# Phase-A layer norm split over two statistics slots, with a reordered pipeline start and a reordered hand-over into attention

A Trainium2 kernel in raw Bass, reviewed for correctness before it was run.

## The reference

~~~python
import numpy as np
import jax
import jax.numpy as jnp
def _softmax(x, axis=-1):
    return jax.nn.softmax(x, axis=axis)
def _gelu(x):
    return jax.nn.gelu(x, approximate=True)
def _silu(x):
    return jax.nn.silu(x)
def _sigmoid(x):
    return jax.nn.sigmoid(x)
def _layernorm(x, axis=-1, eps=1e-05):
    m = jnp.mean(x, axis=axis, keepdims=True)
    v = jnp.var(x, axis=axis, keepdims=True)
    return (x - m) / jnp.sqrt(v + eps)
def _scatter_add(tgt, idx, src, axis=0):
    return tgt.at[idx].add(src)
def _segment_sum(src, seg, n):
    return jax.ops.segment_sum(src, seg, n)
kernel_name = 'mk_cond_seq_d2_seqx_r4_937145'
def setup_inputs(seed: int=0):
    np.random.seed(seed)
    _w = jnp.asarray
    def _rec_inputs():
        import jax
        import jax.numpy as jnp
        _rk = jax.random.key(seed)
        x = -0.0003482 + 1 * jax.random.normal(jax.random.fold_in(_rk, 1), (2, 1024, 288), jnp.float32)
        _lenS = 1024 - jax.random.randint(jax.random.fold_in(_rk, 7), (2,), 0, max(1, 1024 // 4) + 1, jnp.int32)
        _lenS2 = 1024 - jax.random.randint(jax.random.fold_in(_rk, 8), (2,), 0, max(1, 1024 // 4) + 1, jnp.int32)
        cond_1152 = 0.00257642 + 1.0011 * jax.random.normal(jax.random.fold_in(_rk, 11), (2, 288), jnp.float32)
        return (x, cond_1152)
    x, cond_1152 = _rec_inputs()
    def _L0_cond_setup():
        import jax, jax.numpy as jnp
        import numpy as np
        from jax.scipy.linalg import expm
        N, D, COND_DIM = (288, 64, 288)
        B, T = (16, 256)
        def _rotation(cond, W, b):
            v = jax.nn.silu(cond) @ W.T + b
            iu, ju = jnp.triu_indices(D, k=1)
            A = jnp.zeros((cond.shape[0], D, D), dtype=v.dtype)
            A = A.at[:, iu, ju].set(v).at[:, ju, iu].set(-v)
            return expm(A)
        key = jax.random.key(seed)
        k1, k2, k3, k4, k5 = jax.random.split(key, 5)
        x = jax.random.normal(k1, (B, T, N), dtype=jnp.float32)
        cond = jax.random.normal(k2, (B, COND_DIM), dtype=jnp.float32)
        P = jax.random.normal(k3, (N, D), dtype=jnp.float32)
        n_skew = D * (D - 1) // 2
        bound = 1.0 / np.sqrt(COND_DIM)
        W = jax.random.uniform(k4, (n_skew, COND_DIM), minval=-bound, maxval=bound, dtype=jnp.float32)
        b = jax.random.uniform(k5, (n_skew,), minval=-bound, maxval=bound, dtype=jnp.float32)
        return {'x': x, 'cond': cond, 'P': P, 'W': W, 'b': b}
    _L0_cond_all = _L0_cond_setup()
    _L0_cond_in = {k: v for k, v in _L0_cond_all.items() if k in ('P', 'W', 'b')}
    del _L0_cond_all
    def _L1_cond_setup():
        import jax, jax.numpy as jnp
        import numpy as np
        H = 288
        NH = 16
        HD = H // NH
        MLP = int(H * 4.0)
        EPS = 1e-06
        def _ln(z, scale=None):
            m = jnp.mean(z, axis=-1, keepdims=True)
            v = jnp.mean(jnp.square(z - m), axis=-1, keepdims=True)
            y = (z - m) * jax.lax.rsqrt(v + EPS)
            if scale is not None:
                y = y * scale
            return y
        key = jax.random.key(seed)
        ks = jax.random.split(key, 16)
        B, N = (16, 256)
        x = jax.random.normal(ks[0], (B, N, H), dtype=jnp.float32)
        c = jax.random.normal(ks[1], (B, H), dtype=jnp.float32)
        def xav(k, fan_in, fan_out):
            lim = np.sqrt(6.0 / (fan_in + fan_out))
            return jax.random.uniform(k, (fan_in, fan_out), jnp.float32, -lim, lim)
        w_mod = 0.02 * jax.random.normal(ks[2], (H, 6 * H), dtype=jnp.float32)
        b_mod = 0.02 * jax.random.normal(ks[3], (6 * H,), dtype=jnp.float32)
        w_qkv = xav(ks[4], H, 3 * H)
        b_qkv = jnp.zeros((3 * H,), jnp.float32)
        g_q = jnp.ones((HD,), jnp.float32)
        g_k = jnp.ones((HD,), jnp.float32)
        w_proj = xav(ks[5], H, H)
        b_proj = jnp.zeros((H,), jnp.float32)
        w1 = xav(ks[6], H, MLP)
        b1 = jnp.zeros((MLP,), jnp.float32)
        w2 = xav(ks[7], MLP, H)
        b2 = jnp.zeros((H,), jnp.float32)
        return dict(x=x, c=c, w_mod=w_mod, b_mod=b_mod, w_qkv=w_qkv, b_qkv=b_qkv, g_q=g_q, g_k=g_k, w_proj=w_proj, b_proj=b_proj, w1=w1, b1=b1, w2=w2, b2=b2)
    _L1_cond_all = _L1_cond_setup()
    _L1_cond_in = {k: v for k, v in _L1_cond_all.items() if k in ('w_mod', 'b_mod', 'w_qkv', 'b_qkv', 'g_q', 'g_k', 'w_proj', 'b_proj', 'w1', 'b1', 'w2', 'b2')}
    del _L1_cond_all
    return {'x': x, 'cond_1152': cond_1152, 'L0_cond_P': _L0_cond_in['P'], 'L0_cond_W': _L0_cond_in['W'], 'L0_cond_b': _L0_cond_in['b'], 'L1_cond_w_mod': _L1_cond_in['w_mod'], 'L1_cond_b_mod': _L1_cond_in['b_mod'], 'L1_cond_w_qkv': _L1_cond_in['w_qkv'], 'L1_cond_b_qkv': _L1_cond_in['b_qkv'], 'L1_cond_g_q': _L1_cond_in['g_q'], 'L1_cond_g_k': _L1_cond_in['g_k'], 'L1_cond_w_proj': _L1_cond_in['w_proj'], 'L1_cond_b_proj': _L1_cond_in['b_proj'], 'L1_cond_w1': _L1_cond_in['w1'], 'L1_cond_b1': _L1_cond_in['b1'], 'L1_cond_w2': _L1_cond_in['w2'], 'L1_cond_b2': _L1_cond_in['b2']}
def reference(x, cond_1152, L0_cond_P, L0_cond_W, L0_cond_b, L1_cond_w_mod, L1_cond_b_mod, L1_cond_w_qkv, L1_cond_b_qkv, L1_cond_g_q, L1_cond_g_k, L1_cond_w_proj, L1_cond_b_proj, L1_cond_w1, L1_cond_b1, L1_cond_w2, L1_cond_b2):
    import jax
    import jax.numpy as jnp
    def _L0_cond_ref(x, cond, P, W, b):
        import jax, jax.numpy as jnp
        import numpy as np
        from jax.scipy.linalg import expm
        N, D, COND_DIM = (288, 64, 288)
        B, T = (16, 256)
        def _rotation(cond, W, b):
            v = jax.nn.silu(cond) @ W.T + b
            iu, ju = jnp.triu_indices(D, k=1)
            A = jnp.zeros((cond.shape[0], D, D), dtype=v.dtype)
            A = A.at[:, iu, ju].set(v).at[:, ju, iu].set(-v)
            return expm(A)
        U, _ = jnp.linalg.qr(P)
        R = _rotation(cond, W, b)
        z = jnp.einsum('btn,nd->btd', x, U)
        z_rot = jnp.einsum('btd,bde->bte', z, R)
        x_rot = x + jnp.einsum('btd,nd->btn', z_rot - z, U)
        return x_rot
    def _L1_cond_ref(x, c, w_mod, b_mod, w_qkv, b_qkv, g_q, g_k, w_proj, b_proj, w1, b1, w2, b2):
        import jax, jax.numpy as jnp
        import numpy as np
        H = 288
        NH = 16
        HD = H // NH
        MLP = int(H * 4.0)
        EPS = 1e-06
        def _ln(z, scale=None):
            m = jnp.mean(z, axis=-1, keepdims=True)
            v = jnp.mean(jnp.square(z - m), axis=-1, keepdims=True)
            y = (z - m) * jax.lax.rsqrt(v + EPS)
            if scale is not None:
                y = y * scale
            return y
        B, N, _ = x.shape
        mod = jax.nn.swish(c) @ w_mod + b_mod
        sh_msa, sc_msa, g_msa, sh_mlp, sc_mlp, g_mlp = jnp.split(mod, 6, axis=1)
        xn = _ln(x) * (1 + sc_msa[:, None, :]) + sh_msa[:, None, :]
        qkv = xn @ w_qkv + b_qkv
        qkv = qkv.reshape(B, N, 3, NH, HD).transpose(2, 0, 3, 1, 4)
        q, k, v = (qkv[0], qkv[1], qkv[2])
        q = _ln(q, g_q)
        k = _ln(k, g_k)
        attn = jax.nn.softmax(jnp.einsum('bhqd,bhkd->bhqk', q, k) * HD ** (-0.5), axis=-1)
        o = jnp.einsum('bhqk,bhkd->bhqd', attn, v)
        o = o.transpose(0, 2, 1, 3).reshape(B, N, H) @ w_proj + b_proj
        x = x + g_msa[:, None, :] * o
        xn2 = _ln(x) * (1 + sc_mlp[:, None, :]) + sh_mlp[:, None, :]
        h = jax.nn.gelu(xn2 @ w1 + b1, approximate=True)
        x = x + g_mlp[:, None, :] * (h @ w2 + b2)
        return x
    x = _L0_cond_ref(x, cond_1152, L0_cond_P, L0_cond_W, L0_cond_b)
    x = _L1_cond_ref(x, cond_1152, L1_cond_w_mod, L1_cond_b_mod, L1_cond_w_qkv, L1_cond_b_qkv, L1_cond_g_q, L1_cond_g_k, L1_cond_w_proj, L1_cond_b_proj, L1_cond_w1, L1_cond_b1, L1_cond_w2, L1_cond_b2)
    return x
_drawn_inputs = setup_inputs
def setup_inputs(seed=0):
    import zlib
    import numpy as np
    out = dict(_drawn_inputs(seed))
    spreads = {'L1_cond_b_qkv': (0.0, 0.395),
     'L1_cond_g_q': (1.0, 0.6),
     'L1_cond_g_k': (1.0, 0.6),
     'L1_cond_b_proj': (0.0, 0.408),
     'L1_cond_b1': (0.0, 0.489),
     'L1_cond_b2': (0.0, 0.412)}
    factors = {'L1_cond_b_mod': 5.236}
    for name, (base, spread) in spreads.items():
        noise = np.random.default_rng([zlib.crc32(name.encode()), seed]).standard_normal(out[name].shape)
        drawn = base * np.exp(spread * noise) if base else spread * noise
        out[name] = jnp.asarray(drawn.astype(out[name].dtype))
    for name, factor in factors.items():
        out[name] = (out[name] * factor).astype(out[name].dtype)
    return out
~~~

## The kernel before

This version passed the check below.

Parts that the change does not touch are left out, as marked.

~~~python
from contextlib import ExitStack
import numpy as np
import concourse.bass as bass
from concourse import mybir
F32 = mybir.dt.float32
F16 = mybir.dt.float16
ALU = mybir.AluOpType
ACT = mybir.ActivationFunctionType
AX = mybir.AxisListType
B, T, H = 2, 1024, 288
D = 64
NH, HD = 16, 18
MLP = 4 * H
P128 = 128
TILES = T // P128
NT = B * TILES
KC = 96
NC = H // KC
HG = 4
GROUPS = B * NH // HG
GW = HG * HD
PARTS = 3
ROWS = 64
HP = HG // 2
PV_LAG = 2
EPS = 1e-6
SCORE_BOUND = 60.0
LAG = 8
SQUARINGS = 8
TAYLOR = 6
ROUNDS = SQUARINGS + TAYLOR
FF = MLP // P128
CH = 256
REM = H - 2 * P128
BIAS = slice(PARTS * REM, PARTS * REM + 2)
REM_ROWS = BIAS.stop
W_SCALE = 64.0
CHUNKS = B * T // CH
SH_MSA, SC_MSA, G_MSA, SH_MLP, SC_MLP, G_MLP = range(6)
T_AFTER = {9: 0, 12: 1}
O_AFTER = 3
# ... lines 42 to 54 left out
RING_PAIRS, RING_LEN = ring_units()
RING_AT = {p: (kind, n) for pair in RING_PAIRS for kind, n, p in pair}
def build(nc, x, x_t, cond_t, P, P_t, W_fold, b_fold, w_mod, b_mod_cols, b_mod, w_qkv, b_qkv, g_q, g_k,
          w_proj, b_proj, w1, b1_cols, w2, b2, out):
    with ExitStack() as ctx:
        def sb(name, shape, dt=F32):
            return ctx.enter_context(nc.sbuf_tensor(name, shape, dt))
        def sem(name):
            return ctx.enter_context(nc.semaphore(name))
        ps = ctx.enter_context(nc.psum_tensor("ps", [P128, 8, 512], F32))
        ident = sb("ident", [P128, P128])
        ident16 = sb("ident16", [P128, P128], F16)
        neg_half = sb("neg_half", [P128, 1])
        x_sb = sb("x_sb", [P128, NT, H])
        o_tok = sb("o_tok", [P128, GROUPS, TILES, GW])
        w_proj_sb = sb("w_proj_sb", [KC, NC, H])
        mod_cols = sb("mod_cols", [P128, 4, 3, B])
        gate = sb("gate", [P128, 2, B, H])
        gate_bias = sb("gate_bias", [P128, 2, B, H])
        b1_sb = sb("b1_sb", [P128, FF])
        stats = sb("stats", [P128, 6])
        mean_var = sb("mean_var", [P128, 2, 2])
        var_eps = sb("var_eps", [P128, 2])
        rstd = sb("rstd", [P128, 2])
        xn = sb("xn", [P128, H])
        x_cur = sb("x_cur", [P128, 2, H])
        eps_layer = sb("eps_layer", [P128, 1])
        eps_head = sb("eps_head", [P128, 1])
        wqkv_low = sb("wqkv_low", [P128, 2, 3 * H], F16)
        g_row = sb("g_row", [P128, H])
        qkn = sb("qkn", [P128, GROUPS, TILES, 2, HG, HD])
        v_all = sb("v_all", [P128, GROUPS, TILES, HG, HD])
        arena1 = sb("arena1", [P128, 8192])
        w_qkv_sb = arena1[:, 0:3 * 3 * H].rearrange("p (c n) -> p c n", c=3)
        z0_all = arena1[0:D, 2592:2592 + NT * P128].rearrange("p (t k) -> p t k", t=NT)
        xT = arena1[:, 4640:4640 + 2 * 3 * P128].rearrange("p (j c k) -> p j c k", j=2, c=3)
        xT_h = arena1[:, 5408:5792].bitcast(F16).rearrange("p (j c k) -> p j c k", j=2, c=3)
# ... lines 92 to 95 left out
        Y = arena1[0:D, 6976:6976 + B * H].rearrange("p (b f) -> p b f", b=B)
# ... lines 97 to 105 left out
        def c_mem(*shape):
            nonlocal c_at
            n = int(np.prod(shape))
            c_at += n
            names = "abc"[:len(shape)]
# ... lines 111 to 179 left out
        X = qk_mem[0:D, 256:768].rearrange("p (s m j) -> p s m j", s=2, m=4)
        FW = qk_mem[0:D, 768:896].rearrange("p (b j) -> p b j", b=B)
# ... lines 182 to 191 left out
        v_dram = nc.dram_tensor("v_scratch", [B, 4, 512], F32).ap()
# ... lines 193 to 276 left out
        ROW_TILES = B * NH * TILES
# ... lines 278 to 325 left out
        def _(pool):
# ... lines 327 to 336 left out
            select(ident[:, :], ALU.not_equal, 1.0, 0, [[-1, P128]], 1).then_inc(ident_ready, 1)
            pool.memset(neg_half[:, :], -0.5).then_inc(const_step, 1)
            n_const += 1
            pool.memset(eps_layer[:, :], EPS).then_inc(const_step, 1)
            pool.memset(eps_head[:, :], HD * EPS * W_SCALE ** 2).then_inc(const_step, 1)
            n_const += 2
            n_rs = 0
            def diagonal_rsqrt():
                nonlocal n_rs
                n_rs += 1
                pool.wait_ge(diag_ready, n_rs)
                pool.tensor_tensor(diag_rs[:, :], diag[:, :], neg_half[0:D, 0:1], ALU.pow).then_inc(diagrs_ready, 1)
            for c in range(8):
                if c == 5:
# ... lines 351 to 355 left out
                if c == 0:
                    pool.memset(silu[:, :, :], 0.0).then_inc(silu_step, 1)
                    pool.wait_ge(silu_step, 2)
                    pool.tensor_scalar(ex[:, :, :], ex[:, :, :], 1.0, None, ALU.add).then_inc(silu_step, 1)
            step(pool.memset(flip[:, :], 0.0))
            step(select(flip[:, :], ALU.not_equal, 1.0, -(D - 1), [[1, D]], 1))
# ... lines 362 to 376 left out
            for c in range(3):
# ... lines 378 to 381 left out
                pool.wait_ge(wscale, c + 1)
                pool.tensor_tensor(w, w, w_sum[0:rows, c, :].unsqueeze(2).broadcast_to([rows, 32, HD]), ALU.add).then_inc(wcen_ready, 1)
            for _ in range(2):
                diagonal_rsqrt()
            pool.wait_ge(fold_loaded, 16)
            pool.wait_ge(wf_loaded, 48)
            pool.tensor_tensor(fold_b, fold, bf[:, :].unsqueeze(1).broadcast_to([32, B, D]), ALU.add).then_inc(foldb_ready, 1)
            pool.wait_ge(foldb_ready, 1)
            for part, mask in ((v_up, fold_up), (v_low, fold_low)):
# ... lines 391 to 401 left out
            def split_wqkv(c):
# ... lines 403 to 406 left out
                if c < 2:
                    pool.tensor_tensor(wqkv_low[:, c, :], w, high, ALU.subtract).then_inc(wqkv_split, 1)
                else:
                    part_step(pool.tensor_tensor(bias_low[BIAS, :], w[BIAS, :], high[BIAS, :], ALU.subtract))
                    pool.tensor_tensor(high[REM:2 * REM, :], w[REM:2 * REM, :], high[REM:2 * REM, :], ALU.subtract).then_inc(wqkv_split, 1)
                pool.wait_ge(wqkv_split, c + 1)
            def join_bias():
                high = wqkv_high[BIAS, 2, :]
                part_step(pool.tensor_scalar(high, high, ident[BIAS, BIAS.start:BIAS.start + 1], None, ALU.mult))
                part_step(pool.tensor_scalar(bias_low[BIAS, :], bias_low[BIAS, :], ident[BIAS, BIAS.start + 1:BIAS.stop], None, ALU.mult))
                pool.tensor_tensor(high, high, bias_low[BIAS, :], ALU.add).then_inc(wqkv_split, 1)
                pool.wait_ge(wqkv_split, 4)
            pool.wait_ge(v_ready, 1)
# ... lines 420 to 423 left out
            diagonal_rsqrt()
            join_bias()
            pool.memset(xT_h[BIAS, :, 2, :], 1.0).then_inc(ones_set, 1)
            pool.wait_ge(ones_set, 1)
            for _ in range(2):
                diagonal_rsqrt()
            pool.wait_ge(gate_ready, 4)
            for r in range(2):
                for b in range(B):
                    pool.tensor_tensor(gate_bias[:, r, b, :], gate[:, r, b, :], bo_row[:, r, :], ALU.mult).then_inc(rows_ready, 1)
            def layer_rstd(n, j):
                pool.wait_ge(mv_ready, n + 1)
                pool.tensor_tensor(var_eps[:, 0:1], mean_var[:, 0, 1:2], eps_layer[:, :], ALU.add).then_inc(vareps_ready, 1)
                pool.wait_ge(vareps_ready, n + 1)
                pool.tensor_tensor(rstd[:, 0:1], var_eps[:, 0:1], neg_half[:, 0:1], ALU.pow).then_inc(rstd_ready, 1)
                pool.tensor_copy(x_sb[:, bass.ds(n, 1), :].rearrange("p t f -> p (t f)"), x_cur[:, j, :]).then_inc(xkept, 1)
            def low_part(n, j):
                low = slice(2 * REM, 3 * REM)
                pool.wait_ge(cast_ready, n + 1)
                pool.tensor_tensor(xT_l[:, j, :, :], xT[:, j, 0:2, :], xT_h[:, j, 0:2, :], ALU.subtract).then_inc(low_step, 1)
                pool.wait_ge(low_step, n + 1)
                pool.tensor_tensor(xT_h[low, j, 2, :], xT[low, j, 2, :], xT_h[low, j, 2, :], ALU.subtract).then_inc(low_ready, 1)
                pool.wait_ge(low_ready, n + 1)
            pool.wait_ge(flag_ready, 2)
            def step_a(n, j, batch):
                if batch[3] is not None:
                    layer_rstd(n + 3, 1 - j)
                if isinstance(n, int) and n == TILES + TILES - 3:
                    pool.wait_ge(v_kept, TILES)
                    for g in range(2):
                        copy_v(g, g)
                if batch[2] is not None:
                    low_part(n + 2, j)
                t = n - TILES * batch[0]
                k = qkn[:, 4 * batch[0]:4 * batch[0] + 4, bass.ds(t, 1), 1, :, :].rearrange("p g t h d -> p g (t h d)")
                pool.wait_ge(qkn_ready, 2 * n + 2)
                pool.tensor_tensor(k, k, g_row[:, :].rearrange("p (g f) -> p g f", g=4), ALU.mult).then_inc(kg_ready, 1)
            def copy_v(g, par):
                wait(pool, pv_done, 16 * g - 16)
                pool.tensor_copy(v_op[:, par, :, :, 0:HD].rearrange("p t h d -> p (t h) d"),
                                 v_all[:, bass.ds(g, 1), :, :, :].rearrange("p g t h d -> p (g t h d)")).then_inc(vop_ready, 1)
            pool.memset(v_op[:, :, :, :, HD:HD + 1], 1.0).then_inc(vop_set, 1)
            pool.memset(v_op[:, :, :, :, HD + 1:32], 0.0).then_inc(vop_set, 1)
            pool.memset(qk_split[:, :, :, :, PARTS * HD:ROWS], 0.0).then_inc(vop_set, 1)
            for n in range(3):
                layer_rstd(n, n % 2)
                if n > 0:
                    low_part(n - 1, n - 1)
            tiles_of(pool, step_a)
            pool.wait_ge(v_kept, NT)
            with pool.Fori(0, GROUPS // 2 - 1) as i:
                copy_v(2 * i + 2, 0)
                copy_v(2 * i + 3, 1)
            def c_inputs(n, j, b):
                t = n - TILES * b
# ... lines 479 to 482 left out
                pool.tensor_tensor(x_gb[:, j, :], x_sb[:, bass.ds(n, 1), :].rearrange("p t f -> p (t f)"),
                                   gate_bias[:, 0, b, :], ALU.add).then_inc(xgb_ready, 1)
            def c_rstd(n, j):
                pool.wait_ge(mv2_ready, n + 1)
                pool.tensor_tensor(var_eps[:, j:j + 1], mean_var[:, j, 1:2], eps_layer[:, :], ALU.add).then_inc(vareps2_ready, 1)
                pool.wait_ge(vareps2_ready, n + 1)
                pool.tensor_tensor(rstd[:, j:j + 1], var_eps[:, j:j + 1], neg_half[:, 0:1], ALU.pow).then_inc(rstd2_ready, 1)
            def c_out_residual(c_no, n, j, b):
                wait(pool, y_ready[j], c_no)
                pool.tensor_tensor(x_gb2[:, j, :], x_cur[:, j, :],
                                   gate_bias[:, 1, b, :], ALU.add).then_inc(xgb2_ready[j], 1)
            pool.wait_ge(o_ready, GROUPS)
            where_shifted(pool, lambda: pool.wait_ge(row_done, ROW_TILES))
# ... lines 496 to 499 left out
            def chunk_c(c_no, n0, b, b_next):
                if b_next is not None:
                    for j in range(2):
                        c_inputs(n0 + 2 + j, j, b_next)
                for j in range(2):
                    c_out_residual(c_no, n0 + j, j, b)
                if b_next is not None:
                    for j in range(2):
                        c_rstd(n0 + 2 + j, j)
            pairs_of(pool, chunk_c)
        @block.scalar
        def _(act):
# ... lines 512 to 549 left out
            for b in range(B):
                act.wait_ge(k_psum, 3 + b)
                act.activation(Y[:, b, :], ps[0:D, 5 + b, 0:H], ACT.Copy).then_inc(k_ready, 1)
            def fill_z(n, j):
                wait(act, rot_ready, n - 1)
                act.activation(z_slot[:, j, :], z0_all[:, bass.ds(n, 1), :].rearrange("p t k -> p (t k)"),
# ... lines 556 to 563 left out
                ins.then_inc(xT_ready, 1)
            def cast(n, j):
                act.wait_ge(xT_ready, n + 1)
                wait(act, qkv_psum, 3 * n - 3)
                act.activation(xT_h[:, j, 0:2, :], xT[:, j, 0:2, :], ACT.Copy)
                act.activation(xT_h[0:PARTS * REM, j, 2, :], xT[0:PARTS * REM, j, 2, :], ACT.Copy).then_inc(cast_ready, 1)
            act.wait_ge(z0_ready, NT // 2)
            for n in range(2):
                fill_z(n, n)
            act.wait_ge(modcol_ready, 10)
            for n in range(2):
                modulate(n, n, 0)
                cast(n, n)
            fill_z(2, 0)
            def step_a(n, j, batch):
                if batch[3] is not None:
                    fill_z(n + 3, 1 - j)
                act.wait_ge(qkv_psum, 3 * n + 2)
                wait(act, ssq_ready, n)
                act.activation(qk_sq, ps[:, 2 + 3 * j:4 + 3 * j, 0:H], ACT.Square).then_inc(sq_ready, 1)
                if batch[2] is not None:
                    modulate(n + 2, j, batch[2])
                act.wait_ge(ssq_ready, n + 1)
                wait(act, hrstd_ready, n)
                act.activation(head_sd, head_ssq, ACT.Sqrt, bias=eps_head[:, :]).then_inc(hsd_ready, 1)
                act.wait_ge(qkv_psum, 3 * n + 3)
                t = n - TILES * batch[0]
                act.activation(v_all[:, 4 * batch[0]:4 * batch[0] + 4, bass.ds(t, 1), :, :].rearrange("p g t h d -> p g (t h d)"),
                               ps[:, 4 + 3 * j, 0:H].rearrange("p (g f) -> p g f", g=4), ACT.Copy, scale=1.0 / W_SCALE).then_inc(v_kept, 1)
                if batch[2] is not None:
                    cast(n + 2, j)
            tiles_of(act, step_a)
# ... lines 596 to 631 left out
            def chunk_c(c_no, n0, b, b_next):
                for m in range(FF):
                    act.wait_ge(h_psum, FF * c_no + m + 1)
                    act.activation(hid[:, m, :], ps[:, 3 + m % 3, 0:CH], ACT.Gelu_apprx_tanh,
                                   scale=1.0 / W_SCALE, bias=b1_sb[:, m:m + 1]).then_inc(h_ready, 1)
                    if b_next is not None and m in (1, 4):
                        c_turn_o(n0 + 2 + (m == 4), int(m == 4))
                if b_next is not None:
                    for j in range(2):
                        c_turn_x(n0 + 2 + j, j, b_next)
            pairs_of(act, chunk_c)
        @block.tensor
        def _(pe):
            Z, M, N = ps[:, 0, :], ps[:, 1, :], ps[:, 2, :]
# ... lines 646 to 761 left out
            E = X[:, (ROUNDS - 1) % 2, :, :]
# ... lines 763 to 773 left out
            pe.wait_ge(k_ready, 4)
            def rotate(n, j, b):
                pe.wait_ge(zslot_ready, n + 1)
                wait(pe, xrot_ready, n)
                pe.matmul(ps[:, 0, 0:H], z_slot[:, j, :], Y[:, b, :], start=True, stop=True).then_inc(rot_ready, 1)
            def turn(n):
                pe.wait_ge(xn_ready, n + 1)
                wait(pe, xT_ready, n)
                for c in range(2):
                    pe.transpose(ps[:, 1, P128 * c:P128 * c + P128], xn[:, P128 * c:P128 * c + P128], ident[:, :])
                for g in range(PARTS):
                    mm = pe.matmul(ps[REM * g:REM * g + REM, 1, 2 * P128:3 * P128], xn[:, 2 * P128:H], ident[:, :],
                                   start=True, stop=True, tile_position=(0, REM * g))
                mm.then_inc(xT_psum, 1)
            def qkv(n, j, a):
                to, cols = ps[:, 2 + 3 * j + a, 0:H], slice(H * a, H * a + H)
                for c in range(2):
                    for i, (xs, w) in enumerate(((xT_h, wqkv_high), (xT_h, wqkv_low), (xT_l, wqkv_high))):
                        pe.matmul(to, xs[:, j, c, :], w[:, c, cols], start=(c == i == 0), stop=False)
                pe.matmul(to, xT_h[0:REM_ROWS, j, 2, :], wqkv_high[0:REM_ROWS, 2, cols], start=False, stop=True).then_inc(qkv_psum, 1)
            for n in range(3):
                rotate(n, n % 2, 0)
                if n < 2:
                    turn(n)
            pe.wait_ge(wqkv_split, 4)
            pe.wait_ge(ones_set, 1)
            def step_a(n, j, batch):
                pe.wait_ge(low_ready, n + 1)
                wait(pe, qkn_ready, 2 * n - 2)
                wait(pe, v_kept, n - 1)
                qkv(n, j, 0)
                qkv(n, j, 1)
                if batch[3] is not None:
                    rotate(n + 3, 1 - j, batch[3])
                if batch[2] is not None:
                    turn(n + 2)
                qkv(n, j, 2)
            tiles_of(pe, step_a)
            def bank(slot, a):
                return ps[:, 2 * slot + a, :]
            def slot_free(g, p, before, after):
                back = (p - 3) % RING_LEN
                while back not in RING_AT or back < p and (
                        RING_AT[back][0] == "O" and not before or RING_AT[back][0] == "T" and not after):
                    back = (back - 3) % RING_LEN
                kind, n = RING_AT[back]
# ... lines 820 to 861 left out
            def group_b(g, par, before, after):
                for v in range(16):
                    for kind, n, p in RING_PAIRS[v]:
                        if kind == "S":
                            slot_free(g, p, before, after)
                            scores(g, n, par, p % 3)
                        elif kind == "T" and after:
                            slot_free(g, p, before, after)
                            turn_qk(g + 1, n, p % 3)
                        elif kind == "O" and before:
                            slot_free(g, p, before, after)
                            turn_o(g - 1, p % 3)
                        if kind == "S" and n % 2 == 1:
                            if v >= PV_LAG:
                                weigh_v(g, v - PV_LAG, par)
                            elif before:
                                weigh_v(g - 1, 16 - PV_LAG + v, 1 - par)
            pe.wait_ge(vop_set, 3)
            pe.wait_ge(qkn_ready, 2 * NT - 2)
            for h in range(HP):
                turn_qk(0, h, h)
            pe.wait_ge(v_kept, NT)
            group_b(0, 0, False, True)
            with pe.Fori(0, GROUPS // 2 - 1) as i:
# ... lines 886 to 984 left out
        def _(dve):
            Z, M, N = ps[:, 0, :], ps[:, 1, :], ps[:, 2, :]
# ... lines 987 to 990 left out
            def read_diagonal():
                dve.tensor_tensor_reduce(out=junk[:, :], in0=Z[0:D, 0:D], in1=ident[0:D, 0:D], scale=1.0, scalar=0.0,
                                         op0=ALU.mult, op1=ALU.add, accum_out=diag[:, :]).then_inc(diag_ready, 1)
            def scale_r(j):
                dve.wait_ge(diagrs_ready, j + 1)
                wait(dve, w_ready, LAG * j)
                dve.tensor_scalar(R_half[:, :], Z[0:D, 0:D], diag_rs[:, 0:1], 0.5, ALU.mult, ALU.mult).then_inc(r_ready, 1)
            def z_step(k):
                dve.wait_ge(z_ready, k + 1)
                if k % LAG == LAG - 1:
                    read_diagonal()
                if k % LAG == 0 and k > 0:
                    scale_r(k // LAG - 1)
                if k == D - 1:
# ... lines 1005 to 1012 left out
            def m_step(k):
                dve.wait_ge(m_ready, k + 1)
                if k % LAG == 0:
                    dve.wait_ge(r_ready, k // LAG + 1)
                dve.tensor_scalar(signs[:, k:k + 1], M[0:D, k:k + 1], 0.0, -0.5, ALU.is_ge, ALU.add).then_inc(sign_step, 1)
                if k == D - 1:
                    return
                dve.wait_ge(sign_step, k + 1)
                dve.scalar_tensor_tensor(out=pivot_half[:, :], in0=M[0:D, k:k + 1], scalar=signs[:, k:k + 1],
                                         in1=R_half[:, k:k + 1], op0=ALU.mult, op1=ALU.add).then_inc(pivot_ready, 1)
                dve.scalar_tensor_tensor(out=w_row[:, k % 2, :], in0=M[0:D, 0:D], scalar=signs[:, k:k + 1], in1=R_half[:, :],
                                         op0=ALU.mult, op1=ALU.add).then_inc(w_ready, 1)
                dve.wait_ge(pivot_ready, k + 1)
                dve.reciprocal(pivot_rcp[:, :], pivot_half[:, :]).then_inc(prcp_ready, 1)
# ... lines 1027 to 1030 left out
            def weight_sum(c):
# ... lines 1032 to 1034 left out
                dve.tensor_reduce(w_sum[0:rows, c, :], w_qkv_sb[0:rows, c, 0:2 * H].rearrange("p (h d) -> p h d", d=HD), AX.X,
                                  ALU.add).then_inc(wsum_ready, 1)
            def modulation_columns():
                dve.wait_ge(modT_psum, 2)
                chunks = ((P128, slice(0, 2)), (PARTS * REM, slice(2, 3)))
                for s, (bank, row) in enumerate(((7, 0), (7, 32), (7, 96), (6, 0))):
                    for rows, cs in chunks:
                        src = ps[0:rows, bank, 0:3 * P128].rearrange("p (c q) -> p c q", c=3)[:, cs, row:row + B]
                        dve.tensor_tensor(mod_cols[0:rows, s, cs, :], src,
                                          bm_cols[0:rows, s, cs].unsqueeze(2).broadcast_to([rows, cs.stop - cs.start, B]),
                                          ALU.add).then_inc(modcol_ready, 1)
                dve.wait_ge(modcol_ready, 8)
                for rows, cs in chunks:
                    dve.tensor_scalar(mod_cols[0:rows, 1:4:2, cs, :], mod_cols[0:rows, 1:4:2, cs, :], 1.0, None, ALU.add).then_inc(modcol_ready, 1)
            def gate_rows(r, b):
                dve.wait_ge(gate_psum, 2 * r + b + 1)
                if r == b == 0:
                    dve.wait_ge(row_loaded, 16 * 6)
                dve.tensor_tensor(gate[:, r, b, :], ps[:, 5, 0:H], bm_row[:, r, :], ALU.add).then_inc(gate_ready, 1)
            for it in range(D + LAG):
                if it < D:
# ... lines 1056 to 1067 left out
            dve.tensor_tensor_reduce(out=junk[:, :], in0=signs[:, :], in1=ident[0:D, 0:D], scale=-2.0, scalar=0.0,
                                     op0=ALU.mult, op1=ALU.add, accum_out=sign_of[:, :]).then_inc(sign_ready, 1)
            dve.wait_ge(sign_ready, 1)
            dve.tensor_scalar(Winv[:, :], Z[0:D, D:2 * D], diag_rs[:, 0:1], sign_of[:, 0:1], ALU.mult, ALU.mult).then_inc(winv_ready, 1)
            def tile_of(n):
                return x_sb[:, bass.ds(n, 1), :].rearrange("p t f -> p (t f)")
            def split_qk(g):
                src = qkn[:, bass.ds(g, 1), :, :, :, :].rearrange("p g t a h d -> p (g t) a h d")
                part = [qk_split[:, :, :, :, HD * r:HD * r + HD] for r in range(PARTS)]
                wait(dve, t_psum, HP * g)
                for a in range(2):
                    dve.tensor_copy(part[0][:, :, a], src[:, :, a]).then_inc(split_h, 1)
                for a, low, high in ((0, 2, 1), (1, 1, 2)):
                    dve.wait_ge(split_h, 2 * g + 1 + a)
                    dve.tensor_tensor(part[low][:, :, a], src[:, :, a], part[0][:, :, a], ALU.subtract).then_inc(split_ready, 1)
                    dve.tensor_copy(part[high][:, :, a], part[0][:, :, a]).then_inc(split_ready, 1)
            def rotated(n, j):
                dve.wait_ge(rot_ready, n + 1)
                wait(dve, xkept, n - 1)
                dve.tensor_tensor(x_cur[:, j, :], ps[:, 0, 0:H], tile_of(n), ALU.add).then_inc(xrot_ready, 1)
                dve.wait_ge(xrot_ready, n + 1)
                dve.bn_stats(stats[:, :], x_cur[:, j, :]).then_inc(stats_ready, 1)
            def mean_and_variance():
                dve.bn_aggr(mean_var[:, 0, :], stats[:, :]).then_inc(mv_ready, 1)
            def normalise(n, j):
                dve.wait_ge(rstd_ready, n + 1)
                wait(dve, xT_psum, n)
                dve.tensor_scalar(xn[:, :], x_cur[:, j, :], mean_var[:, 0, 0:1], rstd[:, 0:1], ALU.subtract, ALU.mult).then_inc(xn_ready, 1)
            def square_sums(n):
                dve.wait_ge(sq_ready, n + 1)
                dve.tensor_reduce(head_ssq, qk_sq.rearrange("p a (h d) -> p (a h) d", d=HD), AX.X, ALU.add).then_inc(ssq_ready, 1)
            def head_norms(n, t, j, b):
                dve.wait_ge(hsd_ready, n + 1)
                wait(dve, qkn_ready, 2 * n)
                dve.reciprocal(head_rstd, head_sd).then_inc(hrstd_ready, 1)
                dve.wait_ge(hrstd_ready, n + 1)
                for a, src in enumerate((ps[:, 2 + 3 * j, 0:H], ps[:, 3 + 3 * j, 0:H])):
                    dve.tensor_tensor(qkn[:, 4 * b:4 * b + 4, bass.ds(t, 1), a, :, :].rearrange("p g t h d -> p g (t h) d"),
                                      src.rearrange("p (g h d) -> p g h d", g=4, h=HG),
                                      head_rstd[:, 16 * a:16 * a + 16].rearrange("p (g h) -> p g h", g=4).unsqueeze(3)
                                      .broadcast_to([P128, 4, HG, HD]), ALU.mult).then_inc(qkn_ready, 1)
            dve.wait_ge(rows_ready, 2)
            dve.tensor_tensor(xn[:, :], g_row[:, :], g_row[:, :], ALU.mult).then_inc(g_step, 1)
            dve.wait_ge(g_step, 1)
            dve.tensor_reduce(var_eps[:, 0:1], xn[:, :], AX.X, ALU.max).then_inc(g_step, 1)
            dve.wait_ge(g_step, 2)
            bound = HD * SCORE_BOUND ** 2
            dve.tensor_scalar(unshifted_ok[:, :], var_eps[0:1, 0:1], bound, None, ALU.is_le).then_inc(flag_ready, 1)
            dve.tensor_scalar(q_factor[:, :], var_eps[:, 0:1], bound, None, ALU.is_le).then_inc(flag_ready, 1)
            dve.wait_ge(flag_ready, 2)
            dve.wait_ge(x_loaded, 16 * B)
            for n in range(3):
                rotated(n, n % 2)
                dve.wait_ge(stats_ready, n + 1)
                mean_and_variance()
                normalise(n, n % 2)
            def step_a(n, j, batch):
                after = batch[3] is not None
                if after:
                    rotated(n + 3, 1 - j)
                    dve.wait_ge(stats_ready, n + 4)
                square_sums(n)
                if after:
                    mean_and_variance()
                head_norms(n, n - TILES * batch[0], j, batch[0])
                if after:
                    normalise(n + 3, 1 - j)
                if isinstance(n, int) and n == TILES + TILES - 3:
                    dve.wait_ge(kg_ready, TILES)
                    split_qk(0)
            tiles_of(dve, step_a)
            def read_operands(g, par, h, slot):
                dve.wait_ge(t_psum, HP * g + h + 1)
                dve.tensor_scalar(qk_op[:, par, 0, h, :], ps[:, 2 * slot, :].bitcast(F16), q_factor[:, :], None, ALU.mult)
                ins = dve.tensor_copy(qk_op[:, par, 1, h, :], ps[:, 2 * slot + 1, :].bitcast(F16))
                ins.then_inc(op_ready, 1)
# ... lines 1144 to 1155 left out
            def group_b(g, par, before, after):
                if before:
                    read_output(g - 1)
                for kind, n, slot in units:
                    if kind == "T" and after:
                        if n == 0:
                            split_qk(g + 1)
                        read_operands(g + 1, 1 - par, n, slot)
                    if kind == "O" and before:
                        divide_output(g - 1, slot)
            def split_weights():
# ... lines 1167 to 1170 left out
                dve.wait_ge(w_half, 2)
                dve.scalar_tensor_tensor(out=w1_h[low, 2, :], in0=w1_sb[low, 2, :], scalar=W_SCALE, in1=w1_h[low, 2, :],
                                         op0=ALU.mult, op1=ALU.subtract).then_inc(w_split, 1)
                for c in range(2):
                    dve.scalar_tensor_tensor(out=w1_l[:, c, :], in0=w1_sb[:, c, :], scalar=W_SCALE, in1=w1_h[:, c, :],
                                             op0=ALU.mult, op1=ALU.subtract).then_inc(w_split, 1)
                dve.wait_ge(w2_loaded, 16)
                dve.tensor_scalar(w2_h, w2_sb, W_SCALE, None, ALU.mult).then_inc(w_half, 1)
                dve.wait_ge(w_half, 3)
                for ms in (slice(0, 3), slice(3, 6), slice(6, 9)):
                    dve.scalar_tensor_tensor(out=w2_l[:, ms, :], in0=w2_sb[:, ms, :], scalar=W_SCALE, in1=w2_h[:, ms, :],
                                             op0=ALU.mult, op1=ALU.subtract).then_inc(w_split, 1)
            dve.wait_ge(kg_ready, NT)
            for h in range(HP):
                read_operands(0, 0, h, h)
            group_b(0, 0, False, True)
            with dve.Fori(0, GROUPS // 2 - 1) as i:
                group_b(2 * i + 1, 1, True, True)
                group_b(2 * i + 2, 0, True, True)
            group_b(GROUPS - 1, 1, True, False)
            dve.wait_ge(vop_ready, GROUPS)
            where(dve, False, split_weights)
            read_output(GROUPS - 1)
            divide_output(GROUPS - 1, 0)
            def row_head_dve(g, h, m):
                for a in range(2):
                    dve.tensor_copy(row_qk[:, a, :, :].unsqueeze(2),
                                    qkn[:, bass.ds(g, 1), :, a, bass.ds(h, 1), :].rearrange("p g t h d -> p (g t) h d")).then_inc(row_in, 1)
# ... lines 1199 to 1219 left out
            where_shifted(dve, row_attention)
            def c_gate(n, b, stats_of):
                dve.wait_ge(proj_ready, n + 1)
                wait(dve, x2_ready, n)
                if stats_of is not None:
                    dve.wait_ge(stats2_ready, stats_of + 1)
                dve.tensor_tensor(gated, ps[:, 1, 0:H], gate[:, 0, b, :], ALU.mult).then_inc(gated_ready, 1)
            def c_add(n, j, uses):
                dve.wait_ge(gated_ready, n + 1)
                dve.wait_ge(xgb_ready, n + 1)
                wait(dve, xgb2_ready[j], uses)
                dve.tensor_tensor(x_cur[:, j, :], gated, x_gb[:, j, :], ALU.add).then_inc(x2_ready, 1)
                dve.wait_ge(x2_ready, n + 1)
                dve.bn_stats(stats[:, :], x_cur[:, j, :]).then_inc(stats2_ready, 1)
            def c_mean_and_variance(j):
                dve.bn_aggr(mean_var[:, j, :], stats[:, :]).then_inc(mv2_ready, 1)
            def c_normalise(n, j, stats_of):
                dve.wait_ge(rstd2_ready, n + 1)
                wait(dve, xT2_psum, n)
                if stats_of is not None:
                    dve.wait_ge(stats2_ready, stats_of + 1)
                dve.tensor_scalar(xn[:, :], x_cur[:, j, :], mean_var[:, j, 0:1], rstd[:, j:j + 1], ALU.subtract, ALU.mult).then_inc(xn2_ready, 1)
            def split_x(n, j):
                dve.wait_ge(xT2_ready, n + 1)
                cols, low = slice(P128 * j, P128 * j + P128), slice(2 * REM, 3 * REM)
                dve.tensor_copy(xn2_h[0:PARTS * REM, 2, cols], xn2T[0:PARTS * REM, 2, cols]).then_inc(xh_ready, 1)
                dve.tensor_copy(xn2_h[:, 0:2, cols], xn2T[:, 0:2, cols]).then_inc(xh_ready, 1)
                dve.wait_ge(xh_ready, 2 * n + 2)
                dve.tensor_tensor(xn2_h[low, 2, cols], xn2T[low, 2, cols], xn2_h[low, 2, cols], ALU.subtract)
                dve.tensor_tensor(xn2_l[:, :, cols], xn2T[:, 0:2, cols], xn2_h[:, 0:2, cols], ALU.subtract).then_inc(xsplit_ready, 1)
            def split_hid(c_no, m):
                dve.wait_ge(h_ready, FF * c_no + m + 1)
                dve.tensor_copy(hid_h[:, m, :], hid[:, m, :]).then_inc(hh_ready, 1)
                dve.wait_ge(hh_ready, FF * c_no + m + 1)
                dve.tensor_tensor(hid_l[:, m, :], hid[:, m, :], hid_h[:, m, :], ALU.subtract).then_inc(hl_ready, 1)
            def c_first(n0, b, uses):
                c_gate(n0, b, None)
# ... lines 1257 to 1263 left out
            def c_result(n, j, b, c_no):
# ... lines 1265 to 1269 left out
                wait(dve, y_stored[j], 16 * c_no)
                dve.tensor_tensor(y_out[:, j, :], gated2[:, j, :], x_gb2[:, j, :], ALU.add).then_inc(y_ready[j], 1)
            c_first(0, 0, 0)
            c_second(0, 0, 0)
# ... lines 1274 to 1276 left out
            def chunk_c(c_no, n0, b, b_next):
                for m in range(FF):
                    split_hid(c_no, m)
                    if b_next is not None and m == 2:
                        c_first(n0 + 2, b_next, c_no + 1)
                if b_next is not None:
                    c_second(n0 + 2, b_next, c_no + 1)
                c_result(n0, 0, b, c_no)
                if b_next is not None:
                    c_normalise(n0 + 3, 1, None)
                    for j in range(2):
# ... lines 1288 to 1299 left out
def rows_of_128(vectors):
    full = vectors[:, :2 * P128].reshape(-1, 2, P128)
    rest = np.tile(vectors[:, 2 * P128:], (1, 4))[:, None, :]
    return np.concatenate([full, rest], axis=1).transpose(2, 0, 1)
def kernel(**inputs):
# ... lines 1305 to 1308 left out
    W = np.concatenate([a["L0_cond_W"], np.zeros((1, H), a["L0_cond_W"].dtype)])
# ... lines 1310 to 1334 left out
    args = [nc.dram_tensor(k, v.shape, mybir.dt.from_np(v.dtype), kind="ExternalInput").ap() for k, v in arrays.items()]
    out = nc.dram_tensor("out", (B, T, H), F32, kind="ExternalOutput").ap()
# ... lines 1337 to 1340 left out
~~~

## The change

The change gives the layer-norm statistics, variance and reciprocal deviation one slot per tile parity, so that consecutive tiles no longer share them. The first three tiles are then software-pipelined: the rotation of the next tile and its statistics run while the previous tile is still waiting for its `rstd`, on the vector, scalar and tensor engines alike. At the end of phase A, the first two V copies on the Pool engine move behind the last two k scalings. The vector engine reads the first transposed operands before it waits for the last k scaling.

~~~diff
--- before.py
+++ after.py
@@ -71,9 +71,9 @@
         mod_cols = sb("mod_cols", [P128, 4, 3, B])
         gate = sb("gate", [P128, 2, B, H])
         gate_bias = sb("gate_bias", [P128, 2, B, H])
         b1_sb = sb("b1_sb", [P128, FF])
-        stats = sb("stats", [P128, 6])
+        stats = sb("stats", [P128, 2, 6])
         mean_var = sb("mean_var", [P128, 2, 2])
         var_eps = sb("var_eps", [P128, 2])
         rstd = sb("rstd", [P128, 2])
         xn = sb("xn", [P128, H])
@@ -432,11 +432,11 @@
                 for b in range(B):
                     pool.tensor_tensor(gate_bias[:, r, b, :], gate[:, r, b, :], bo_row[:, r, :], ALU.mult).then_inc(rows_ready, 1)
             def layer_rstd(n, j):
                 pool.wait_ge(mv_ready, n + 1)
-                pool.tensor_tensor(var_eps[:, 0:1], mean_var[:, 0, 1:2], eps_layer[:, :], ALU.add).then_inc(vareps_ready, 1)
+                pool.tensor_tensor(var_eps[:, j:j + 1], mean_var[:, j, 1:2], eps_layer[:, :], ALU.add).then_inc(vareps_ready, 1)
                 pool.wait_ge(vareps_ready, n + 1)
-                pool.tensor_tensor(rstd[:, 0:1], var_eps[:, 0:1], neg_half[:, 0:1], ALU.pow).then_inc(rstd_ready, 1)
+                pool.tensor_tensor(rstd[:, j:j + 1], var_eps[:, j:j + 1], neg_half[:, 0:1], ALU.pow).then_inc(rstd_ready, 1)
                 pool.tensor_copy(x_sb[:, bass.ds(n, 1), :].rearrange("p t f -> p (t f)"), x_cur[:, j, :]).then_inc(xkept, 1)
             def low_part(n, j):
                 low = slice(2 * REM, 3 * REM)
                 pool.wait_ge(cast_ready, n + 1)
@@ -447,18 +447,17 @@
             pool.wait_ge(flag_ready, 2)
             def step_a(n, j, batch):
                 if batch[3] is not None:
                     layer_rstd(n + 3, 1 - j)
-                if isinstance(n, int) and n == TILES + TILES - 3:
-                    pool.wait_ge(v_kept, TILES)
-                    for g in range(2):
-                        copy_v(g, g)
                 if batch[2] is not None:
                     low_part(n + 2, j)
                 t = n - TILES * batch[0]
                 k = qkn[:, 4 * batch[0]:4 * batch[0] + 4, bass.ds(t, 1), 1, :, :].rearrange("p g t h d -> p g (t h d)")
                 pool.wait_ge(qkn_ready, 2 * n + 2)
                 pool.tensor_tensor(k, k, g_row[:, :].rearrange("p (g f) -> p g f", g=4), ALU.mult).then_inc(kg_ready, 1)
+                if isinstance(n, int) and n in (NT - 2, NT - 1):
+                    pool.wait_ge(v_kept, TILES)
+                    copy_v(n - (NT - 2), n % 2)
             def copy_v(g, par):
                 wait(pool, pv_done, 16 * g - 16)
                 pool.tensor_copy(v_op[:, par, :, :, 0:HD].rearrange("p t h d -> p (t h) d"),
                                  v_all[:, bass.ds(g, 1), :, :, :].rearrange("p g t h d -> p (g t h d)")).then_inc(vop_ready, 1)
@@ -572,10 +571,11 @@
                 fill_z(n, n)
             act.wait_ge(modcol_ready, 10)
             for n in range(2):
                 modulate(n, n, 0)
+                if n == 0:
+                    fill_z(2, 0)
                 cast(n, n)
-            fill_z(2, 0)
             def step_a(n, j, batch):
                 if batch[3] is not None:
                     fill_z(n + 3, 1 - j)
                 act.wait_ge(qkv_psum, 3 * n + 2)
@@ -790,12 +790,13 @@
                 for c in range(2):
                     for i, (xs, w) in enumerate(((xT_h, wqkv_high), (xT_h, wqkv_low), (xT_l, wqkv_high))):
                         pe.matmul(to, xs[:, j, c, :], w[:, c, cols], start=(c == i == 0), stop=False)
                 pe.matmul(to, xT_h[0:REM_ROWS, j, 2, :], wqkv_high[0:REM_ROWS, 2, cols], start=False, stop=True).then_inc(qkv_psum, 1)
-            for n in range(3):
-                rotate(n, n % 2, 0)
-                if n < 2:
-                    turn(n)
+            rotate(0, 0, 0)
+            rotate(1, 1, 0)
+            turn(0)
+            rotate(2, 0, 0)
+            turn(1)
             pe.wait_ge(wqkv_split, 4)
             pe.wait_ge(ones_set, 1)
             def step_a(n, j, batch):
                 pe.wait_ge(low_ready, n + 1)
@@ -1080,20 +1081,26 @@
                 for a, low, high in ((0, 2, 1), (1, 1, 2)):
                     dve.wait_ge(split_h, 2 * g + 1 + a)
                     dve.tensor_tensor(part[low][:, :, a], src[:, :, a], part[0][:, :, a], ALU.subtract).then_inc(split_ready, 1)
                     dve.tensor_copy(part[high][:, :, a], part[0][:, :, a]).then_inc(split_ready, 1)
-            def rotated(n, j):
+            def rotated(n, j, stats_of=None):
                 dve.wait_ge(rot_ready, n + 1)
+                if stats_of is not None:
+                    dve.wait_ge(stats_ready, stats_of + 1)
                 wait(dve, xkept, n - 1)
                 dve.tensor_tensor(x_cur[:, j, :], ps[:, 0, 0:H], tile_of(n), ALU.add).then_inc(xrot_ready, 1)
+                if stats_of is not None:
+                    mean_and_variance(1 - j)
                 dve.wait_ge(xrot_ready, n + 1)
-                dve.bn_stats(stats[:, :], x_cur[:, j, :]).then_inc(stats_ready, 1)
-            def mean_and_variance():
-                dve.bn_aggr(mean_var[:, 0, :], stats[:, :]).then_inc(mv_ready, 1)
-            def normalise(n, j):
+                dve.bn_stats(stats[:, j, :], x_cur[:, j, :]).then_inc(stats_ready, 1)
+            def mean_and_variance(j):
+                dve.bn_aggr(mean_var[:, j, :], stats[:, j, :]).then_inc(mv_ready, 1)
+            def normalise(n, j, stats_of=None):
                 dve.wait_ge(rstd_ready, n + 1)
                 wait(dve, xT_psum, n)
-                dve.tensor_scalar(xn[:, :], x_cur[:, j, :], mean_var[:, 0, 0:1], rstd[:, 0:1], ALU.subtract, ALU.mult).then_inc(xn_ready, 1)
+                if stats_of is not None:
+                    dve.wait_ge(stats_ready, stats_of + 1)
+                dve.tensor_scalar(xn[:, :], x_cur[:, j, :], mean_var[:, j, 0:1], rstd[:, j:j + 1], ALU.subtract, ALU.mult).then_inc(xn_ready, 1)
             def square_sums(n):
                 dve.wait_ge(sq_ready, n + 1)
                 dve.tensor_reduce(head_ssq, qk_sq.rearrange("p a (h d) -> p (a h) d", d=HD), AX.X, ALU.add).then_inc(ssq_ready, 1)
             def head_norms(n, t, j, b):
@@ -1115,21 +1122,24 @@
             dve.tensor_scalar(unshifted_ok[:, :], var_eps[0:1, 0:1], bound, None, ALU.is_le).then_inc(flag_ready, 1)
             dve.tensor_scalar(q_factor[:, :], var_eps[:, 0:1], bound, None, ALU.is_le).then_inc(flag_ready, 1)
             dve.wait_ge(flag_ready, 2)
             dve.wait_ge(x_loaded, 16 * B)
-            for n in range(3):
-                rotated(n, n % 2)
-                dve.wait_ge(stats_ready, n + 1)
-                mean_and_variance()
-                normalise(n, n % 2)
+            rotated(0, 0)
+            rotated(1, 1, 0)
+            normalise(0, 0, 1)
+            mean_and_variance(1)
+            rotated(2, 0)
+            normalise(1, 1, 2)
+            mean_and_variance(0)
+            normalise(2, 0)
             def step_a(n, j, batch):
                 after = batch[3] is not None
                 if after:
                     rotated(n + 3, 1 - j)
                     dve.wait_ge(stats_ready, n + 4)
                 square_sums(n)
                 if after:
-                    mean_and_variance()
+                    mean_and_variance(1 - j)
                 head_norms(n, n - TILES * batch[0], j, batch[0])
                 if after:
                     normalise(n + 3, 1 - j)
                 if isinstance(n, int) and n == TILES + TILES - 3:
@@ -1179,11 +1189,11 @@
                 dve.wait_ge(w_half, 3)
                 for ms in (slice(0, 3), slice(3, 6), slice(6, 9)):
                     dve.scalar_tensor_tensor(out=w2_l[:, ms, :], in0=w2_sb[:, ms, :], scalar=W_SCALE, in1=w2_h[:, ms, :],
                                              op0=ALU.mult, op1=ALU.subtract).then_inc(w_split, 1)
-            dve.wait_ge(kg_ready, NT)
             for h in range(HP):
                 read_operands(0, 0, h, h)
+            dve.wait_ge(kg_ready, NT)
             group_b(0, 0, False, True)
             with dve.Fori(0, GROUPS // 2 - 1) as i:
                 group_b(2 * i + 1, 1, True, True)
                 group_b(2 * i + 2, 0, True, True)
@@ -1229,11 +1239,11 @@
                 dve.wait_ge(xgb_ready, n + 1)
                 wait(dve, xgb2_ready[j], uses)
                 dve.tensor_tensor(x_cur[:, j, :], gated, x_gb[:, j, :], ALU.add).then_inc(x2_ready, 1)
                 dve.wait_ge(x2_ready, n + 1)
-                dve.bn_stats(stats[:, :], x_cur[:, j, :]).then_inc(stats2_ready, 1)
+                dve.bn_stats(stats[:, j, :], x_cur[:, j, :]).then_inc(stats2_ready, 1)
             def c_mean_and_variance(j):
-                dve.bn_aggr(mean_var[:, j, :], stats[:, :]).then_inc(mv2_ready, 1)
+                dve.bn_aggr(mean_var[:, j, :], stats[:, j, :]).then_inc(mv2_ready, 1)
             def c_normalise(n, j, stats_of):
                 dve.wait_ge(rstd2_ready, n + 1)
                 wait(dve, xT2_psum, n)
                 if stats_of is not None:
~~~

## The check

The check is the build for the chip, then a run in the instruction-level simulator with its race detector on. The run must end, and the outputs must be finite and agree with the reference within bounds. The ways it can end:

A. it passes
B. a data race: two accesses to the same memory (SBUF, PSUM or DRAM) that nothing orders, a PSUM bank conflict among them
C. a semaphore race: a wait that different increments can meet, or an increment or clear that is not ordered with a wait and can change what the wait sees
D. deadlock or hang: instructions wait on each other for ever, whether the build finds the cycle, the simulator stops, or the run times out
E. NaN or inf turns up in an output or on the way
F. wrong values: finite, but they differ from the reference by more than the check allows
G. a read of memory that was never written or still holds another tile's data, or an access out of bounds
H. the build refuses the kernel: no space, an operand or instruction that the hardware rules do not allow, or a check of the builder such as low-precision accumulation
I. the chip stops the program with an error

## The review, before the run

**Start-up order, the largest risk.** PE now runs `rotate(0)`, `rotate(1)`, `turn(0)`, `rotate(2)`, `turn(1)`.
- `rotate(2)` needs `zslot_ready` 3. ACT gives it in `fill_z(2, 0)`, now placed after `modulate(0)` and before `cast(0)`.
- `modulate(0)` needs `turn(0)`, which PE issues before `rotate(2)`. Had `fill_z(2, 0)` stayed after `modulate(1)`, it would have waited for `turn(1)`, which is behind `rotate(2)`; the move removes that cycle.
- `fill_z(2, 0)` waits for `rot_ready` 1, so `z_slot[0]` has been read.
- DVE reaches `normalise(0, 0, 1)` with `mv_ready` 1 already issued inside `rotated(1, 1, 0)`, so Pool can deliver `rstd_ready` 1.
- `rotated(2, 0)` needs `rot_ready` 3 and `xkept` 1. Both follow from `normalise(0)` and `layer_rstd(0)`.
- Pool's order is rstd 0, rstd 1, low 0, rstd 2, low 1. `low_part(0)` needs only `cast(0)`, and `low_part(1)` needs `turn(1)`, so there is no cycle.

**`stats`.** Each `bn_aggr` needs its own engine's `bn_stats` to have finished.
- Tile 0: `stats_ready` 1 is waited in `rotated(1, 1, 0)`.
- Tile 1: `stats_ready` 2 is waited in `normalise(0, 0, 1)`.
- Tile 2: `stats_ready` 3 is waited in `normalise(1, 1, 2)`.
- Loop: `dve.wait_ge(stats_ready, n + 4)` is still there.
- Rewrites of `stats[0]` come after `rstd_ready` 1, hence after `mv_ready` 1.

**`mean_var`, `var_eps`, `rstd`.** DVE uses slot `1 - j` for tile n+3, and Pool calls `layer_rstd(n + 3, 1 - j)`. The start uses `n % 2` on both sides.
- Pool rewrites `rstd[1-j]` for tile n+3 after `mv_ready` n+4. That increment follows `rot_ready` n+4.
- PE's `rotate(n+3)` comes after `turn(n+1)`, which waited for `xn_ready` n+2, so the last reader `normalise(n+1)` is done.
- The flag computation uses column 0 of `var_eps`, and Pool waits for `flag_ready` 2.

**`x_cur`, `xn`, `x_sb`.**
- `rotated(2, 0)` overwrites `x_cur[0]`. The Pool copy is covered by `xkept` 1, and the DVE read in `normalise(0)` by `turn(0)` before `rotate(2)`.
- `normalise(1)` overwrites `xn` after `xT_psum` 1, and `normalise(2)` after 2.
- Pool writes `x_sb[n]` only after `mv_ready` n+1, later than the DVE read.

**PSUM in the start.** `rotate` writes bank 0 after `xrot_ready` n. `turn` writes bank 1 after `xT_ready` n. Unchanged and sufficient.

**`copy_v` moved.** It runs at n = 14 and 15 with g = 0 and 1, so `vop_ready` still totals 8. It reads groups 0 and 1 after `v_kept` 8, while ACT writes only groups 4 to 7. The guard needs Python integers at 14 and 15. The old guard relied on 13, and tiles 14 and 15 have no n+2 tile, so they belong to an unrolled tail.

**`kg_ready` wait moved.** `read_operands(0, 0, h, h)` reads banks 0 to 3 and writes `qk_op`; it never touches `qkn`.
- Tile 15 uses banks 5 to 7, and PE's `qkn_ready` 30 covers tile 14's banks 2 and 3.
- Pool's possible late work is `kg(13)` to `kg(15)` on `qkn` and `g_row`, plus the V copies on `v_all` and `v_op`. Pool work ahead of `kg(13)` is covered by `low_ready` 16, which PE took before `turn_qk`.
- `split_qk(1)` still follows the full wait. Pool's `kg(15)` does not depend on these reads, so nothing hangs.
- `op_ready` still follows `head_norms(15)` on DVE, so scores into bank 5 stay ordered. `v_kept` 16 protects banks 4 and 7.

**Phase C.** `c_add(n, j)` and `c_mean_and_variance(j)` use the slot that `mean_var[:, j]` already had. With the writer and the reader of `stats` on the same slot, the separate slots here only remove hazards.

**Shapes and space.** `stats[:, j, :]` is [128, 6], as before. The cost is 24 bytes per partition. The arithmetic is unchanged.

**Least trust.** The early `read_operands` deserves the least, because the layout of `qk_op` is in lines not shown. An alias with a buffer that Pool or ACT still uses for tile 15 would race. Every buffer still pending there is either its own tensor or, like `v_op`, live throughout attention.

Chances: A 90, B 4, C 1, D 2, E 0.5, F 1, G 0.5, H 1, I 0.
Forecast: A

## The result

The version passed the check.

## An earlier try

An earlier version of this change failed with a data race:

~~~text
RaceCondition: Single-core race (core 0)
WRITE(stats) without proper synchronization with prior op READ(stats) which is DVE instruction #559, but this WRITE is only synchronized with DVE instructions through #558.
Prior Instruction I-6440 : DVE BNStatsAggregate out=[dt.float32@mean_var_set:[[4, 128], [1, 2]]] in=[dt.float32@stats_set:[[6, 128], [1, 6]]]  update:S[mv_ready]++1
Current Instruction I-6442 : DVE BNStats wait:S[xrot_ready]>=2 out=[dt.float32@stats_set:[[6, 128], [1, 6]]] in=[dt.float32@x_cur_set+288:[[576, 128], [1, 288]]]  update:S[stats_ready]++1
~~~

From that version to this one:

~~~diff
--- before.py
+++ after.py
@@ -66,19 +66,19 @@
         ident16 = sb("ident16", [P128, P128], F16)
         neg_half = sb("neg_half", [P128, 1])
         x_sb = sb("x_sb", [P128, NT, H])
         o_tok = sb("o_tok", [P128, GROUPS, TILES, GW])
         w_proj_sb = sb("w_proj_sb", [KC, NC, H])
         mod_cols = sb("mod_cols", [P128, 4, 3, B])
         gate = sb("gate", [P128, 2, B, H])
         gate_bias = sb("gate_bias", [P128, 2, B, H])
         b1_sb = sb("b1_sb", [P128, FF])
-        stats = sb("stats", [P128, 6])
+        stats = sb("stats", [P128, 2, 6])
         mean_var = sb("mean_var", [P128, 2, 2])
         var_eps = sb("var_eps", [P128, 2])
         rstd = sb("rstd", [P128, 2])
         xn = sb("xn", [P128, H])
         x_cur = sb("x_cur", [P128, 2, H])
         eps_layer = sb("eps_layer", [P128, 1])
         eps_head = sb("eps_head", [P128, 1])
         wqkv_low = sb("wqkv_low", [P128, 2, 3 * H], F16)
         g_row = sb("g_row", [P128, H])
@@ -1085,21 +1085,21 @@
             def rotated(n, j, stats_of=None):
                 dve.wait_ge(rot_ready, n + 1)
                 if stats_of is not None:
                     dve.wait_ge(stats_ready, stats_of + 1)
                 wait(dve, xkept, n - 1)
                 dve.tensor_tensor(x_cur[:, j, :], ps[:, 0, 0:H], tile_of(n), ALU.add).then_inc(xrot_ready, 1)
                 if stats_of is not None:
                     mean_and_variance(1 - j)
                 dve.wait_ge(xrot_ready, n + 1)
-                dve.bn_stats(stats[:, :], x_cur[:, j, :]).then_inc(stats_ready, 1)
+                dve.bn_stats(stats[:, j, :], x_cur[:, j, :]).then_inc(stats_ready, 1)
             def mean_and_variance(j):
-                dve.bn_aggr(mean_var[:, j, :], stats[:, :]).then_inc(mv_ready, 1)
+                dve.bn_aggr(mean_var[:, j, :], stats[:, j, :]).then_inc(mv_ready, 1)
             def normalise(n, j, stats_of=None):
                 dve.wait_ge(rstd_ready, n + 1)
                 wait(dve, xT_psum, n)
                 if stats_of is not None:
                     dve.wait_ge(stats_ready, stats_of + 1)
                 dve.tensor_scalar(xn[:, :], x_cur[:, j, :], mean_var[:, j, 0:1], rstd[:, j:j + 1], ALU.subtract, ALU.mult).then_inc(xn_ready, 1)
             def square_sums(n):
                 dve.wait_ge(sq_ready, n + 1)
                 dve.tensor_reduce(head_ssq, qk_sq.rearrange("p a (h d) -> p (a h) d", d=HD), AX.X, ALU.add).then_inc(ssq_ready, 1)
@@ -1234,21 +1234,21 @@
                 if stats_of is not None:
                     dve.wait_ge(stats2_ready, stats_of + 1)
                 dve.tensor_tensor(gated, ps[:, 1, 0:H], gate[:, 0, b, :], ALU.mult).then_inc(gated_ready, 1)
             def c_add(n, j, uses):
                 dve.wait_ge(gated_ready, n + 1)
                 dve.wait_ge(xgb_ready, n + 1)
                 wait(dve, xgb2_ready[j], uses)
                 dve.tensor_tensor(x_cur[:, j, :], gated, x_gb[:, j, :], ALU.add).then_inc(x2_ready, 1)
                 dve.wait_ge(x2_ready, n + 1)
-                dve.bn_stats(stats[:, :], x_cur[:, j, :]).then_inc(stats2_ready, 1)
+                dve.bn_stats(stats[:, j, :], x_cur[:, j, :]).then_inc(stats2_ready, 1)
             def c_mean_and_variance(j):
-                dve.bn_aggr(mean_var[:, j, :], stats[:, :]).then_inc(mv2_ready, 1)
+                dve.bn_aggr(mean_var[:, j, :], stats[:, j, :]).then_inc(mv2_ready, 1)
             def c_normalise(n, j, stats_of):
                 dve.wait_ge(rstd2_ready, n + 1)
                 wait(dve, xT2_psum, n)
                 if stats_of is not None:
                     dve.wait_ge(stats2_ready, stats_of + 1)
                 dve.tensor_scalar(xn[:, :], x_cur[:, j, :], mean_var[:, j, 0:1], rstd[:, j:j + 1], ALU.subtract, ALU.mult).then_inc(xn2_ready, 1)
             def split_x(n, j):
                 dve.wait_ge(xT2_ready, n + 1)
                 cols, low = slice(P128 * j, P128 * j + P128), slice(2 * REM, 3 * REM)
~~~

## Which parts matter

Each of these was run through the same check:

- the change without its part at lines 436 to 454 (from `pool.tensor_tensor(var_eps[:, 0:1], mean_var[:, 0, 1:2], eps_layer[:, `) of the kernel before: read memory that it had not written, or went out of bounds ("RuntimeError: Attempt to read data for sbuf tensor rstd (id: 19) accessed memory that's uninitialized")
- the change without its part at lines 794 to 1095 (from `for n in range(3):`) of the kernel before: was refused by the build ("AssertionError: bn_stats output free size must be 6, got 12 /   line 1340, in kernel: build(nc, *args, out) /   line 984, in build: @block.vector")
- the change without its part at lines 1183 to 1235 (from `dve.wait_ge(kg_ready, NT)`) of the kernel before: was refused by the build ("AssertionError: bn_stats output free size must be 6, got 12 /   line 985, in build: @block.vector /   line 1282, in _: c_first(0, 0, 0)")

## Why

**The statistics slots.** The tightest place is `rotated(1, 1, 0)`. It issues the rotation of tile 1, then `mean_and_variance(0)`, then `dve.wait_ge(xrot_ready, n + 1)`, then `bn_stats`. That wait confirms only the `tensor_tensor` in front of the aggregation. It says nothing of the `bn_aggr` between them.

The earlier try shared one `stats` buffer, so `bn_stats` of tile 1 could overwrite what `bn_aggr` of tile 0 was still reading. The tool names exactly this: the READ is "DVE instruction #559", while the write is "only synchronized with DVE instructions through #558". With `stats[:, j, :]` the aggregation reads slot 0 and the new statistics go to slot 1.

A slot comes back only after a full round. `rotated(2, 0)` writes `stats[0]` again behind `normalise(0, 0, 1)`, which waits for `rstd_ready` 1. Pool raises that only after `pool.wait_ge(mv_ready, n + 1)`, so the aggregation of tile 0 has finished. Tile 3 writes `stats[1]` after `normalise(1, 1, 2)` has waited for `rstd_ready` 2, by the same chain.

**Reads after writes on the vector engine.** Each `bn_aggr` needs its `bn_stats` complete. Tile 0 has `stats_ready` 1 inside `rotated(1, 1, 0)`, tile 1 has 2 in `normalise(0, 0, 1)`, and tile 2 has 3 in `normalise(1, 1, 2)`. The loop keeps `dve.wait_ge(stats_ready, n + 4)`. Dropping the last argument of `normalise(0, 0, 1)` or `normalise(1, 1, 2)` would leave such a read unordered (not run); in `rotated(1, 1, 0)` it would drop the aggregation of tile 0 as well.

**Both engines must use the same slot.** Pool calls `layer_rstd(n + 3, 1 - j)` and the vector engine `normalise(n + 3, 1 - j)`. With the Pool part left out, Pool wrote only `rstd[:, 0:1]` while `normalise` read column 1. The simulator stopped on uninitialized `rstd`.

**The start order.** On the vector engine, `normalise(0, 0, 1)` stands behind `rotated(1, 1, 0)`, which needs `rot_ready` 2.
- With the old tensor-engine order, `turn(0)` would stand ahead of `rotate(1)` and wait for `xn_ready` 1 from `normalise(0)`. The vector engine would wait for `rotate(1)`, a cycle (not run).
- The new order issues `rotate(1, 1, 0)` before `turn(0)`, and `rotate(2, 0, 0)` before `turn(1)`.
- `rotate(2)` needs `zslot_ready` 3, so `fill_z(2, 0)` now follows `modulate(0)`. Behind `modulate(1)` it would close another cycle if that function waits for `turn(1)`; its waits are in lines left out (not run).

**The V copies.** The copies run at tiles 14 and 15 with g = 0 and 1. They read batch 0's groups after `v_kept` 8, while batch 1 fills groups 4 to 7. Two copies plus three `Fori` trips of two make 8, which `dve.wait_ge(vop_ready, GROUPS)` needs. If the Python-integer test failed to fire at either tile, that wait would fall short.

**The moved `kg_ready` wait.** `read_operands(0, 0, h, h)` waits for `t_psum`, reads PSUM banks 0 to 3 and writes `qk_op`, never `qkn`. Pool's last k scaling waits for `qkn_ready` 32, already issued by the vector engine, and stands behind `copy_v(0, 0)`, which waits for `v_kept` 8; neither depends on these reads, so they close no ring.

**What is not settled.** The two build refusals, "bn_stats output free size must be 6, got 12", stop at a shape left from the old code. They test neither the start order nor the `kg_ready` move. Those two, the V-copy move and the `fill_z` move rest on reading and on the pass as a whole.

## On a chip

No chip run is shown, so neither the result on the device nor any gain in time is known. The Trainium skill, on the VectorE page, reports measured stale reads between two vector instructions with no semaphore between them; the printed code has a wait for each `stats` read of phase A, so that hazard is covered for those reads, and nothing shown goes further.

## The review in hindsight

The forecast was right. The step that decided it was pairing each `bn_aggr` with a numbered `stats_ready` wait, together with "Rewrites of `stats[0]` come after `rstd_ready` 1, hence after `mv_ready` 1." The tensor-engine order and the move of `fill_z(2, 0)` were also worked out with semaphore counts, though the cycle it says the move removes depends on waits in lines left out.

Its gap is one of emphasis. It placed the least trust in the early `read_operands`, which does rest on lines left out. The earlier try shows that another narrow spot is inside `rotated`, where `mean_and_variance(1 - j)` sits between the rotation and `dve.wait_ge(xrot_ready, n + 1)`. The review never says that this wait does not cover the aggregation, so that only the second slot keeps `bn_stats` off its input. It also spells out reuse for `stats[0]` alone; `stats[1]`, rewritten by tile 3, is covered by the matching `rstd_ready` 2.

## What to carry to other kernels

When an instruction is moved in between a producer and the wait on that producer, check what the wait still covers: it confirms the producer, not the newcomer, even on one engine. If both are compute instructions and the next one overwrites what the newcomer reads, it needs a wait or an explicit drain that covers the newcomer, or a second slot, whose later reuse must be checked in turn; the earlier try raced on just that. When a buffer gains slots, or code starts to use slots it already has, change every engine that writes or reads it together, since Pool left on column 0 made the vector engine read a column of `rstd` that nobody had written. A run with a part left out that stops at a shape check says nothing about the ordering in that part.
